# A change to a kernel

A Trainium2 kernel in raw Bass. Each change is traced through the code before it is run; then its result is given, and at the end why.

## The inputs

From the reference program:

~~~python
kernel_name = 'mk_early_fusion_embed_d1_tok_img2048_r4_a52673'
~~~

The reference program's inputs, by name, type and shape:

~~~text
x: float32 [16, 64, 64, 2]
x_txt: int32 [16, 128]
L0_tok_A: float32 [64, 64, 64, 2]
L0_tok_B: float32 [64, 64, 2]
L0_tok_log_dt: float32 [64, 1]
L0_txt_catid_time_matrix: float32 [168, 512]
L0_attn_W_in: float32 [2192, 512]
L0_attn_conv_w: float32 [1152, 4]
L0_attn_conv_b: float32 [1152]
L0_attn_dt_bias: float32 [16]
L0_attn_A_log: float32 [16]
L0_attn_D: float32 [16]
L0_attn_norm_w: float32 [1024]
L0_attn_W_out: float32 [512, 1024]
L0_ffn_gate_weight: float32 [32, 512]
L0_ffn_gate_up_proj: float32 [32, 384, 512]
L0_ffn_down_proj: float32 [32, 512, 192]
L0_ffn_similarity: float32 [32, 32]
~~~

## The kernel

This version passes the check below. Parts that the changes do not touch are left out, as marked.

~~~python
import concourse.bass as bass
from concourse import mybir
from contextlib import ExitStack
FP32 = mybir.dt.float32
BF16 = mybir.dt.bfloat16
I32 = mybir.dt.int32
U32 = mybir.dt.uint32
ALU = mybir.AluOpType
ACT = mybir.ActivationFunctionType
AX = mybir.AxisListType
P = 128
class Scope:
    def __init__(self, nc, ctx, tag):
        self.nc, self.ctx, self.tag = nc, ctx, tag
    def sb(self, name, shape, dt=FP32):
        return self.ctx.enter_context(self.nc.sbuf_tensor(f"{self.tag}_{name}", shape, dt))
    def bank(self, name, shape):
        return self.ctx.enter_context(self.nc.psum_tensor(f"{self.tag}_{name}", shape, FP32))
    def sem(self, name):
        return self.ctx.enter_context(self.nc.semaphore(f"{self.tag}_{name}"))
class Chain:
    def __init__(self, engine, sem):
        self.engine, self.sem, self.n = engine, sem, 0
    def mark(self, ins):
        ins.then_inc(self.sem, 1)
        self.n += 1
        return self.n
    def wait(self, n=None):
        self.engine.wait_ge(self.sem, self.n if n is None else n)
    def step(self, ins):
        self.mark(ins)
        self.wait()
    def restart(self):
        self.wait()
        self.engine.sem_clear(self.sem)
        self.n = 0
def wait_before(engine, sem, count):
    if not isinstance(count, int) or count > 0:
        engine.wait_ge(sem, count)
TOK_H, TOK_N, TOK_C, TOK_L = 64, 64, 16, 512
GH = 4
GROUPS = 2
TOK_ITERS = TOK_H // (GH * GROUPS)
VCOLS = 64
UROWS = TOK_L // VCOLS
NEUMANN = 4
R_DA, R_DAT, R_DB, R_POW, R_OUT = 4, 5, 6, 7, 16
ROUNDS = 17
def build_tokens(nc, d_u, d_v, d_b, d_c, d_ldt, d_h1):
    with ExitStack() as ctx:
# ... lines 51 to 85 left out
        ACT_N = len(act_rounds)
        dve_rounds = [r for r in range(ROUNDS) if r not in (R_DA, R_DAT, R_OUT)]
        DVE_N = len(dve_rounds)
        def act_before(r):
            return sum(q < r for q in act_rounds)
        def dve_before(r):
            return sum(q < r for q in dve_rounds)
        with nc.Block() as block:
            @block.sync
            def _(sp):
                sp.dma_start(b_all[:], d_b).then_inc(params_in, 16)
                sp.dma_start(c_all[:], d_c).then_inc(params_in, 16)
                sp.dma_start(hdt[:], d_ldt).then_inc(params_in, 16)
                with sp.Fori(0, TOK_ITERS) as i:
                    sp.wait_ge(raw_used, i * GROUPS)
                    sp.dma_start(u_raw[:], d_u[:, bass.ds(i * (GROUPS * GH), GROUPS * GH), :]).then_inc(raw_in, 16)
                    sp.dma_start(v_raw[:], d_v[:, bass.ds(i * (GROUPS * GH), GROUPS * GH), :]).then_inc(raw_in, 16)
                for g in range(GROUPS):
                    sp.wait_ge(out_done[g], 16 * TOK_ITERS)
            @block.gpsimd
            def _(pool):
# ... lines 107 to 121 left out
                with pool.Fori(0, TOK_ITERS) as i:
                    pool.wait_ge(raw_in, i * 32 + 32)
                    for g in range(GROUPS):
# ... lines 125 to 131 left out
                        own.mark(nc.gpsimd.tensor_tensor(v_raw[:, g * GH:(g + 1) * GH, :], v_raw[:, g * GH:(g + 1) * GH, :], hd, ALU.mult))
                        own.wait(own.n - 1)
                        own.mark(nc.gpsimd.tensor_tensor(x[:, g], u_raw[:, g * GH:(g + 1) * GH, :], su, ALU.mult))
                        own.wait(own.n - 1)
                        own.mark(nc.gpsimd.tensor_tensor(xt[:, g], v_raw[:, g * GH:(g + 1) * GH, :], sv, ALU.mult))
                        own.wait(own.n)
                        pool.sem_inc(raw_used, 1)
                        nc.gpsimd.tensor_tensor(f[:, g], x[:, g], idb, ALU.add).then_inc(x_ready[g], 1)
# ... lines 140 to 214 left out
            def _(act):
                act.wait_ge(params_in, 48)
                act.wait_ge(consts, 8)
                nc.scalar.activation(hdt[:], hdt[:], ACT.Exp).then_inc(hdt_done, 1)
                act.wait_ge(hdt_done, 1)
                nc.scalar.mul(hdt[:], hdt[:], 0.5).then_inc(hdt_done, 1)
# ... lines 221 to 237 left out
D = 512
KD = D // P
SLOTS = 168
SEQ_TOK, SEQ_TXT = 64, 128
SEQ = SEQ_TOK + SEQ_TXT
BATCH = 16
D_IN = 1024
MI = D_IN // P
NH, HP, NS = 16, 64, 64
TAPS = 4
PAD = TAPS - 1
COL_Z, COL_X, COL_B = 0, D_IN, 2 * D_IN
COL_DT, COL_C = COL_B + NS, COL_B + NS + NH
PROJ = COL_C + NS
TB, TC = MI, MI + 1
EPS = 1e-5
E, TOPK, PRIM = 32, 8, 4
SEC = TOPK - PRIM
TOKENS = BATCH * SEQ
ROWS = TOKENS + P
XW = D + E
EXP_TILES = TOKENS // P
SLOT_COLS = E * EXP_TILES + 1
PAIRS = BATCH // 2
def row_chunks(n, size):
    return [(a, min(size, n - a)) for a in range(0, n, size)]
def build_table(nc, win, d_win, d_cat, d_ptab, d_ztab):
    parts = row_chunks(SLOTS, P)
    chunks = row_chunks(PROJ, D)
    with ExitStack() as ctx:
# ... lines 268 to 300 left out
        with nc.Block() as block:
            @block.sync
            def _(sp):
                for n, (a, k) in enumerate(parts):
                    sp.dma_start(cat[0:k, n], d_cat[a:a + k, :]).then_inc(cat_in, 16)
                sp.dma_start(win[:], d_win.rearrange("(k p) n -> p k n", p=P)).then_inc(win_in, 16)
                for n, (a, k) in enumerate(parts):
                    sp.wait_ge(probs_done, n + 1)
                    sp.dma_start(d_ptab[a:a + k, :], ex[0:k, n]).then_inc(stored, 16)
                for n, (a, k) in enumerate(parts):
                    sp.wait_ge(z_read, (n + 1) * len(chunks))
                    sp.dma_start(d_ztab[a:a + k, :], zt[0:k, n]).then_inc(stored, 16)
                sp.wait_ge(stored, 64)
            @block.gpsimd
            def _(pool):
                nc.gpsimd.memset(ident[:], 0.0).then_inc(consts, 1)
                nc.gpsimd.memset(mhalf[:], -0.5).then_inc(consts, 1)
                pool.wait_ge(consts, 2)
                nc.gpsimd.affine_select(out=ident[:], in_=ident[:], compare_op=ALU.not_equal, fill=1.0,
                                        base=0, pattern=[[-1, P]], channel_multiplier=1).then_inc(consts, 1)
                for n, (a, k) in enumerate(parts):
                    pool.wait_ge(ve_done, n + 1)
                    nc.gpsimd.tensor_tensor(rstd[0:k, n:n + 1], ve[0:k, n:n + 1], mhalf[0:k, n:n + 1],
                                            ALU.pow).then_inc(rstd_done, 1)
            @block.scalar
            def _(act):
                for n, (a, k) in enumerate(parts):
                    act.wait_ge(nmx_done, n + 1)
                    nc.scalar.activation(ex[0:k, n], cat[0:k, n], ACT.Exp, bias=nmx[0:k, n:n + 1],
                                         accum_out=sm[0:k, n:n + 1]).then_inc(ex_done, 1)
                for n, (a, k) in enumerate(parts):
                    act.wait_ge(t_done, n + 1)
                    nc.scalar.copy(xnt[:, :, a:a + k], (ps_t, ps_t2)[n][:, :, 0:k]).then_inc(xnt_done, 1)
            @block.vector
            def _(dve):
                own = Chain(dve, dve_own)
                for n, (a, k) in enumerate(parts):
                    dve.wait_ge(cat_in, 32)
                    nc.vector.tensor_reduce(nmx[0:k, n:n + 1], cat[0:k, n], AX.X, ALU.max, negate=True).then_inc(nmx_done, 1)
                for n, (a, k) in enumerate(parts):
                    dve.wait_ge(ex_done, n + 1)
# ... lines 342 to 376 left out
RING = 3
PROJ_TILES = ([(COL_B, NS + NH, TB), (COL_C, NS, TC)] + [(COL_X + m * P, P, m) for m in range(MI)]
              + [(COL_Z + m * P, P, m) for m in range(MI)])
CONV_TILES = [TB, TC] + list(range(MI))
N_PROJ, N_CONV = len(PROJ_TILES), len(CONV_TILES)
N_XT = 2 * 2 * 2
N_Y = 2 * MI // 2
N_WO = 3
USES_DVE = N_XT + N_Y + N_WO
USES = N_PROJ + USES_DVE
Q_ROWS, Q_EXP, Q_ONE_HOTS, Q_SIM = (3, 4, 5), 7, 13, 15
EARLY = 6
S0 = P
S1 = SEQ - S0
def build_layer(nc, win, macc, a):
    with ExitStack() as ctx:
# ... lines 393 to 425 left out
        dtn = s.sb("dtn", [NH, 2, SEQ])
# ... lines 427 to 429 left out
        m0 = s.sb("m0", [P, 2, NH, SEQ])
# ... lines 431 to 454 left out
        oh = s.sb("oh", [P, 3, TOPK, E])
# ... lines 456 to 462 left out
        pos = s.sb("pos", [P, 3, E])
        posk = s.sb("posk", [P, 3, TOPK])
# ... lines 465 to 497 left out
        nax_done = s.sem("nax_done")
        sp_done = s.sem("sp_done")
# ... lines 500 to 537 left out
        scat = s.sem("scat")
        dve_own = s.sem("dve_own")
        act_own = s.sem("act_own")
        N_PAR = 13
        with nc.Block() as block:
            @block.sync
            def _(sp):
# ... lines 545 to 556 left out
                def load_tokens(i):
                    src = bass.AP(a["h1"].tensor, i * (2 * TOK_H * VCOLS),
                                  [[VCOLS, P], [TOK_C * TOK_H * VCOLS, UROWS], [1, VCOLS]])
                    sp.dma_start(hin[:].rearrange("p (i j) -> p i j", j=VCOLS), src).then_inc(tok_in, 16)
                def store_rows(k):
                    sp.wait_ge(x2_done, k * 3 + 3)
                    for b in range(2):
                        sp.dma_start(a["out"][bass.ds(k * (2 * SEQ) + b * SEQ, SEQ_TOK), :],
                                     hres[b * SEQ_TOK:(b + 1) * SEQ_TOK, 0]).then_inc(h_out, 16)
                        sp.dma_start(a["out"][bass.ds(k * (2 * SEQ) + b * SEQ + SEQ_TOK, SEQ_TXT), :],
                                     hres[:, 1 + b]).then_inc(h_out, 16)
                def store_routed(k):
                    sp.wait_ge(mk_done, k + 1)
                    for b in range(2):
                        sp.dma_start(a["xg"][bass.ds(k * (2 * SEQ) + b * SEQ, SEQ_TOK), :],
                                     x2[b * SEQ_TOK:(b + 1) * SEQ_TOK, 0]).then_inc(x2_out, 16)
                        sp.dma_start(a["xg"][bass.ds(k * (2 * SEQ) + b * SEQ + SEQ_TOK, SEQ_TXT), :],
                                     x2[:, 1 + b]).then_inc(x2_out, 16)
                def pair(i, first=False, last=False):
                    if not first:
                        store_rows(i - 1)
                    sp.wait_ge(td_in_done, i + 1)
                    sp.dma_start(a["cum"].rearrange("b h t -> h b t"), td_in[0:NH]).then_inc(cum_out, 16)
                    sp.wait_ge(cum_out, i * 16 + 16)
                    for b in range(2):
                        sp.dma_start(m0[:, b], a["cum"][b:b + 1].rearrange("b h t -> b (h t)").to_broadcast([P, NH * SEQ]).rearrange("p (h t) -> p h t", h=NH)).then_inc(cum_in, 16)
                        sp.dma_start(m1[:, b], a["cum"][b:b + 1, :, S0:SEQ].to_broadcast([S1, NH, S1])).then_inc(cum_in, 16)
                    if not first:
                        store_routed(i - 1)
                    if not last:
                        sp.wait_ge(xn_done, i + 1)
                        sp.wait_ge(hin_copied, i + 1)
                        load_tokens(i + 1)
# ... lines 590 to 595 left out
                store_routed(PAIRS - 1)
                sp.wait_ge(h_out, PAIRS * 64)
                sp.wait_ge(x2_out, PAIRS * 64)
            @block.gpsimd
            def _(pool):
# ... lines 601 to 633 left out
                def gather_rows(dst, table, index, b, sem):
                    off = bass.IndirectOffsetOnAxis(ap=index[:, b:b + 1], axis=0)
                    pool.indirect_dma_start(out=dst, out_offset=None, in_=a[table], in_offset=off,
                                            bounds_check=SLOTS - 1).then_inc(sem, 16)
                def next_tokens(i):
                    own.step(nc.gpsimd.tensor_copy(txt_n[:], txt[:, bass.ds(i * 2, 2)]))
                    wait_before(pool, ring_pe, i * USES - USES_DVE)
                    own.step(nc.gpsimd.tensor_tensor(txt_z[:], txt_n[:], zero_i[:], ALU.add))
                    for b in range(2):
                        gather_rows(zt[:, b], "ztab", txt_z, b, gat_z)
                    pool.wait_ge(ve_done, i + 1)
                    nc.gpsimd.tensor_tensor(rstd1[:], ve1[:], mhalf[:, 0:1], ALU.pow).then_inc(rstd_done, 1)
                def fill_lists(k):
                    pool.wait_ge(slot_done, k + 1)
                    own.step(nc.gpsimd.tensor_tensor(slotf[:], posk[:], on[:], ALU.add))
                    own.step(nc.gpsimd.tensor_copy(slot[:], slotf[:]))
                    for j in range(3):
                        for c in range(TOPK):
                            pool.indirect_dma_start(
                                out=a["slots"], out_offset=bass.IndirectOffsetOnAxis(ap=slot[:, j, c:c + 1], axis=0),
                                in_=toki[:, j:j + 1], in_offset=None,
                                bounds_check=P * SLOT_COLS - 1, oob_is_err=False).then_inc(scat, 16)
                def pair(i, first=False, last=False):
                    own.mark(nc.gpsimd.tensor_copy(txt_p[:], txt[:, bass.ds(i * 2, 2)]))
                    wait_before(pool, h_out, i * 64)
                    pool.wait_ge(tok_in, i * 16 + 16)
                    nc.gpsimd.tensor_tensor(hres[:, 0], hin[:], ones[:, 0:1].to_broadcast([P, D]), ALU.mult).then_inc(hin_copied, 1)
                    own.wait()
                    for b in range(2):
                        gather_rows(hres[:, 1 + b], "ptab", txt_p, b, gat_p)
                    if not first:
                        fill_lists(i - 1)
                    if not last:
                        next_tokens(i + 1)
                    pool.wait_ge(ssv_done, i + 1)
                    nc.gpsimd.tensor_tensor(rr[:], ssv[:], mhalf[:], ALU.pow).then_inc(rr_done, 1)
                    pool.wait_ge(ve2_done, i + 1)
                    nc.gpsimd.tensor_tensor(rstd[:], ve[:], mhalf[:], ALU.pow).then_inc(rstd2_done, 1)
                    own.restart()
                next_tokens(0)
                pair(0, first=True)
                with pool.Fori(1, PAIRS - 1) as i:
                    pair(i)
                pair(PAIRS - 1, last=True)
                fill_lists(PAIRS - 1)
                pool.wait_ge(scat, PAIRS * 3 * TOPK * 16)
            @block.scalar
            def _(act):
                act.wait_ge(par_in, N_PAR * 16)
                nc.scalar.activation(ea[:], ea[:], ACT.Exp).then_inc(w_done, 1)
                own = Chain(act, act_own)
                def routed_rows(k, j):
                    act.wait_ge(x2tr_done, k * 3 + j + 1)
                    nc.scalar.copy(x2t[:, j % 2], ps_tr[:]).then_inc(x2t_done, 1)
                def router_exp(k):
                    act.wait_ge(lgs_done, k + 1)
                    nc.scalar.activation(lg[:], lg[:], ACT.Exp).then_inc(lge_done, 1)
                def one_hots(k):
                    act.wait_ge(oht_pe, k + 1)
                    nc.scalar.copy(oht, ps_q[:]).then_inc(oht_done, 1)
                def projected(i, q):
                    act.wait_ge(ring_pe, i * USES + q + 1)
                    return ring[q % RING][:, 0:2 * SEQ].rearrange("p (b t) -> p b t", b=2)
                def z_silu(i, n):
                    nc.scalar.activation(zs[:, n], projected(i, 2 + MI + n), ACT.Silu).then_inc(ring_act, 1)
                def x_silu(i, n):
                    m = CONV_TILES[n]
                    k = P if m < MI else NS
                    act.wait_ge(conv_done, i * N_CONV + n + 1)
                    nc.scalar.activation(xa[0:k, m], xa[0:k, m], ACT.Silu).then_inc(silu_done, 1)
                def pair(i, first=False):
                    act.wait_ge(tr_done, i + 1)
                    nc.scalar.copy(xnt[:], ps_tr[:]).then_inc(xnt_done, 1)
                    for q in range(2 + MI):
                        _, w, m = PROJ_TILES[q]
                        k = min(w, P) if m < MI else NS
                        bank = projected(i, q)
                        if m == TB:
                            nc.scalar.copy(dtr[:], bank[NS:NS + NH]).then_inc(dtr_done, 1)
                        nc.scalar.copy(xr[0:k, m, :, PAD:PAD + SEQ], bank[0:k])
                        nc.scalar.activation(xa[0:k, m], bank[0:k], ACT.Identity, bias=cb[0:k, m:m + 1],
                                             scale=cw[0:k, m, TAPS - 1:TAPS]).then_inc(ring_act, 1)
                        if q == 3:
                            act.wait_ge(nax_done, i + 1)
                            own.step(nc.scalar.activation(dtn[:], dtn[:], ACT.Exp))
                            nc.scalar.activation(dtn[:], dtn[:], ACT.Ln, bias=1.0).then_inc(sp_done, 1)
                        if not first and q in Q_ROWS:
                            routed_rows(i - 1, Q_ROWS.index(q))
                        if not first and q == Q_EXP:
                            router_exp(i - 1)
                    for n in range(EARLY):
                        z_silu(i, n)
                        if not first and 2 + MI + n == Q_ONE_HOTS:
                            one_hots(i - 1)
                        x_silu(i, n)
                    for n in range(EARLY, MI):
                        z_silu(i, n)
                    act.wait_ge(cum_in, i * 64 + 64)
                    act.wait_ge(td_done, i + 1)
                    for b in range(2):
                        for h in range(NH):
                            nc.scalar.activation(m0[:, b, h], m0[:, b, h], ACT.Exp, bias=td[:, b, 0, h:h + 1], scale=-1.0)
                            last = nc.scalar.activation(m1[:, b, h], m1[:, b, h], ACT.Exp, bias=td[0:S1, b, 1, h:h + 1], scale=-1.0)
                        last.then_inc(e_done, 1)
                    for n in range(EARLY, N_CONV):
                        x_silu(i, n)
                    act.wait_ge(y_done, i * 2 + 2)
                    nc.scalar.activation(xa[:, 0:MI].rearrange("p m b t -> p m (b t)"), yb[:], ACT.Square).then_inc(sq_done, 1)
                    act.wait_ge(ss_done, i + 1)
                    nc.scalar.copy(ss_row[:], ps_c[0:1, 0:3 * P]).then_inc(row_done, 1)
                    own.restart()
# ... lines 745 to 752 left out
            def _(pe):
# ... lines 754 to 756 left out
                def ring_wait(i, u):
                    v = u - RING
                    if v < 0:
                        if not isinstance(i, int) or i > 0:
                            use = max(w for w in range(USES) if w % RING == u % RING)
                            pe.wait_ge(ring_dve, i * USES_DVE + (use + 1 - USES))
                    elif v < N_PROJ:
                        pe.wait_ge(ring_act, i * N_PROJ + v + 1)
                    else:
                        pe.wait_ge(ring_dve, i * USES_DVE + v - N_PROJ + 1)
                def routed_rows(k, j):
                    pe.wait_ge(x2_done, k * 3 + j + 1)
                    for t in range(KD):
                        last = tr(ps_tr[:, t], x2[:, j, t * P:(t + 1) * P], ident[:])
                    last.then_inc(x2tr_done, 1)
                def router_logits(k, j):
                    if j == 0:
                        pe.wait_ge(ssv_done, k + 1)
                    pe.wait_ge(x2t_done, k * 3 + j + 1)
                    for t in range(KD):
                        last = mm(ps_g[:, 0, j * E:(j + 1) * E], x2t[:, j % 2, t], gate[:, t], start=t == 0, stop=t == KD - 1)
                    last.then_inc(lg_pe, 1)
                def one_hots(k):
                    pe.wait_ge(oh_done, k + 1)
                    for j in range(3):
                        last = tr(ps_q[:, j], oh[:, j, PRIM:TOPK].rearrange("p k e -> p (k e)"), ident[:])
                    last.then_inc(oht_pe, 1)
                def similarities(k):
                    pe.wait_ge(oht_done, k + 1)
                    for j in range(3):
                        last = mm(ps_q[:, j], oht[:, j], sim4[:], start=True, stop=True)
                    last.then_inc(sim_pe, 1)
                def places(k):
                    pe.wait_ge(mk_done, k + 1)
                    for j in range(3):
                        mm(ps_pos[:, j], lower[:], mk[:, j], start=True, stop=False)
                        for q in range(j):
                            mm(ps_pos[:, j], ones_b[:], mk[:, q], start=False, stop=False)
                        last = mm(ps_pos[:, j], ones_b[:], macc[:], start=False, stop=True)
                    last.then_inc(pos_pe, 1)
                def pair(i, first=False):
                    pe.wait_ge(xn_done, i + 1)
                    for t in range(KD):
                        last = tr(ps_tr[:, t], xn[:, t * P:(t + 1) * P], ident[:])
                    last.then_inc(tr_done, 1)
                    pe.wait_ge(xnt_done, i + 1)
                    for q, (col, w, m) in enumerate(PROJ_TILES):
                        ring_wait(i, q)
                        if q == 9:
                            pe.wait_ge(td_in_done, i + 1)
                        bank = ring[q % RING][0:w, 0:2 * SEQ].rearrange("p (b t) -> p b t", b=2)
                        for t in range(KD):
                            mm(bank[:, :, 0:SEQ_TOK], win[:, t, col:col + w],
                               xnt[:, t].rearrange("p (b t) -> p b t", b=2), start=t == 0, stop=t == KD - 1)
                        if q == 0:
                            pe.wait_ge(gat_z, i * 32 + 32)
                        for b in range(2):
                            last = tr(bank[:, b, SEQ_TOK:SEQ], zt[:, b, col:col + w], ident[:])
                        last.then_inc(ring_pe, 1)
                        if q == 9:
                            for b in range(2):
                                tr(ps_tr[:, 0, b * 48:(b + 1) * 48], td_in[:, b, 0:S0], ident[0:48, 0:48])
                                last = tr(ps_tr[0:S1, 1, b * 48:(b + 1) * 48], td_in[:, b, S0:SEQ], ident[0:48, 0:48])
                            last.then_inc(td_tr, 1)
                        if not first and q - 1 in Q_ROWS:
                            router_logits(i - 1, Q_ROWS.index(q - 1))
                        if not first and q in Q_ROWS:
                            routed_rows(i - 1, Q_ROWS.index(q))
                        if not first and q == Q_ONE_HOTS:
                            one_hots(i - 1)
                        if not first and q == Q_SIM:
                            similarities(i - 1)
                    pe.wait_ge(silu_done, i * N_CONV + 2)
# ... lines 830 to 834 left out
                    def x_transposes(half, u):
                        for b in range(2):
                            for part, (t0, n) in enumerate(((0, S0), (S0, S1))):
                                if part == 0:
                                    ring_wait(i, u)
                                    ring_wait(i, u + 1)
                                for m in range(4):
                                    last = tr(ring[u % RING][0:n, m * P:(m + 1) * P], xa[:, half * 4 + m, b, t0:t0 + n], ident[:])
                                last.then_inc(ring_pe, 1)
                                u += 1
                        return u
# ... lines 846 to 889 left out
                for j in range(3):
                    routed_rows(PAIRS - 1, j)
                    router_logits(PAIRS - 1, j)
                one_hots(PAIRS - 1)
                similarities(PAIRS - 1)
                places(PAIRS - 1)
            @block.vector
            def _(dve):
                v = nc.vector
                own = Chain(dve, dve_own)
                dve.wait_ge(par_in, N_PAR * 16)
                dve.wait_ge(consts, 1)
                v.tensor_tensor(wout[:], wout[:], nw[:].unsqueeze(2).to_broadcast([P, MI, D]), ALU.mult).then_inc(w_done, 1)
                dve.wait_ge(w_done, 2)
                pk = prod.rearrange("p (j k e) -> p (j k) e", k=TOPK, e=E)
                ohk = oh[:].rearrange("p j k e -> p (j k) e")
                def new_tokens(i):
                    dve.wait_ge(tok_in, i * 16 + 16)
                    own.step(v.bn_stats(st[:], hin[:]))
                    own.step(v.bn_aggr(mv1[:], st[:]))
                    v.tensor_scalar(ve1[:], mv1[:, 1:2], EPS, None, ALU.add).then_inc(ve_done, 1)
                def norm_tokens(i):
                    dve.wait_ge(rstd_done, i + 1)
                    wait_before(dve, tr_done, i)
                    v.tensor_scalar(xn[:], hin[:], mv1[:, 0:1], rstd1[:], ALU.subtract, ALU.mult).then_inc(xn_done, 1)
                def routed_rows(k):
                    dve.wait_ge(rstd2_done, k + 1)
                    wait_before(dve, x2_out, k * 64)
                    for j in range(3):
                        v.tensor_scalar(x2[:, j, 0:D], hres[:, j], mv[:, j, 0:1], rstd[:, j:j + 1], ALU.subtract, ALU.mult).then_inc(x2_done, 1)
                def router_choices(k):
                    dve.wait_ge(lg_pe, k * 3 + 3)
                    lgp = ps_g[:, 0, 0:3 * E].rearrange("p (j e) -> p j e", e=E)
                    own.step(v.tensor_reduce(mx[:], lgp, AX.X, ALU.max))
                    v.tensor_tensor(lg[:], lgp, mx[:].unsqueeze(2).to_broadcast([P, 3, E]), ALU.subtract).then_inc(lgs_done, 1)
                    dve.wait_ge(lge_done, k + 1)
                    own.step(v.tensor_reduce(sm[:], lg[:], AX.X, ALU.add))
                    own.step(v.reciprocal(sm[:], sm[:]))
                    own.step(v.tensor_tensor(lg[:], lg[:], sm[:].unsqueeze(2).to_broadcast([P, 3, E]), ALU.mult))
                    for j in range(3):
                        own.step(v.max(top[:, j], lg[:, j]))
                        own.mark(v.max_index(topi[:, j], top[:, j], lg[:, j]))
                    own.step(v.tensor_reduce(sm[:], top[:], AX.X, ALU.add))
                    own.step(v.tensor_copy(topf[:], topi[:]))
                    own.step(v.tensor_scalar(sm[:], sm[:], 1e-12, None, ALU.max))
                    own.step(v.reciprocal(sm[:], sm[:]))
                    own.step(v.tensor_tensor(wts[:], top[:], sm[:].unsqueeze(2).to_broadcast([P, 3, TOPK]), ALU.mult))
                    iot = iota_e[:].unsqueeze(1).to_broadcast([P, 3 * TOPK, E])
                    v.tensor_tensor(oh[:].rearrange("p j k e -> p (j k) e"), iot,
                                    topf[:].rearrange("p j k -> p (j k)").unsqueeze(2).to_broadcast([P, 3 * TOPK, E]),
                                    ALU.is_equal).then_inc(oh_done, 1)
                    dve.wait_ge(oh_done, k + 1)
                def router_weights(k):
                    dve.wait_ge(sim_pe, k + 1)
                    own.step(v.tensor_copy(simr.rearrange("p j k e -> p j (k e)"), ps_q[:]))
                    pr = prod[:, 0:SEC * PRIM * E].rearrange("p (a b e) -> p a b e", a=SEC, b=PRIM)
                    for j in range(3):
                        own.step(v.tensor_tensor(pr, simr[:, j].unsqueeze(2).to_broadcast([P, SEC, PRIM, E]),
                                                 oh[:, j, 0:PRIM].unsqueeze(1).to_broadcast([P, SEC, PRIM, E]), ALU.mult))
                        own.step(v.tensor_reduce(sims[:, j], pr, AX.X, ALU.add))
                    own.step(v.tensor_reduce(best[:], sims[:], AX.X, ALU.max))
                    own.step(v.tensor_tensor(take[:], sims[:], best[:].unsqueeze(3).to_broadcast([P, 3, SEC, PRIM]), ALU.is_equal))
                    own.step(v.tensor_scalar(rem[:], best[:], 0.5, None, ALU.is_ge))
                    own.step(v.tensor_scalar(on[:, :, PRIM:TOPK], rem[:], -1.0, 1.0, ALU.mult, ALU.add))
                    for q in range(PRIM):
                        own.step(v.tensor_tensor(take[:, :, :, q], take[:, :, :, q], rem[:], ALU.mult))
                        own.step(v.tensor_tensor(rem[:], rem[:], take[:, :, :, q], ALU.subtract))
                    own.step(v.tensor_tensor(take[:], take[:], wts[:, :, PRIM:TOPK].unsqueeze(3).to_broadcast([P, 3, SEC, PRIM]), ALU.mult))
                    own.step(v.tensor_reduce(moved[:], take[:].rearrange("p j s q -> p j q s"), AX.X, ALU.add))
                    own.step(v.tensor_tensor(wts[:, :, 0:PRIM], wts[:, :, 0:PRIM], moved[:], ALU.add))
                    own.step(v.tensor_tensor(wts[:, :, PRIM:TOPK], wts[:, :, PRIM:TOPK], on[:, :, PRIM:TOPK], ALU.mult))
                    own.step(v.tensor_scalar(on[:], wts[:], 0.0, None, ALU.is_gt))
                    def per_choice(vals):
                        return vals.rearrange("p j k -> p (j k)").unsqueeze(2).to_broadcast([P, 3 * TOPK, E])
                    own.step(v.tensor_tensor(pk, ohk, per_choice(wts[:]), ALU.mult))
                    own.step(v.tensor_reduce(x2[:, :, D:XW], prod.rearrange("p (j k e) -> p j e k", k=TOPK, e=E), AX.X, ALU.add))
                    v.tensor_scalar(mk[:], x2[:, :, D:XW], 0.0, None, ALU.is_gt).then_inc(mk_done, 1)
                def router_places(k):
                    dve.wait_ge(pos_pe, k + 1)
                    dve.wait_ge(mk_done, k + 1)
                    own.step(v.tensor_copy(pos[:], ps_pos[:]))
                    for j in range(3):
                        own.step(v.tensor_tensor(macc[:], macc[:], mk[:, j], ALU.add))
                    for j in range(3):
                        own.step(v.tensor_tensor(pk[:, j * TOPK:(j + 1) * TOPK], oh[:, j], pos[:, j].unsqueeze(1).to_broadcast([P, TOPK, E]), ALU.mult))
                    own.step(v.tensor_reduce(posk[:].rearrange("p j k -> p (j k)"), pk, AX.X, ALU.add))
                    wait_before(dve, scat, k * (3 * TOPK * 16))
                    own.step(v.tensor_copy(posi[:], posk[:]))
                    own.step(v.tensor_scalar(posi[:], posi[:], 7, None, ALU.arith_shift_right))
                    own.step(v.tensor_copy(hif[:], posi[:]))
                    own.step(v.tensor_scalar(posk[:], posk[:], float(SLOT_COLS), None, ALU.mult))
                    own.step(v.scalar_tensor_tensor(posk[:], hif[:], -float(P * SLOT_COLS - 1), posk[:], ALU.mult, ALU.add))
                    own.step(v.scalar_tensor_tensor(posk[:], topf[:], float(EXP_TILES), posk[:], ALU.mult, ALU.add))
                    own.mark(v.tensor_copy(toki[:], tokf[:]))
                    v.tensor_scalar(on[:], on[:], -1.0e6, 1.0e6, ALU.mult, ALU.add).then_inc(slot_done, 1)
                    own.step(v.tensor_scalar(tokf[:], tokf[:], float(2 * SEQ), None, ALU.add))
                def pair(i, first=False, last=False):
                    if not first:
                        routed_rows(i - 1)
                    dve.wait_ge(dtr_done, i + 1)
                    own.step(v.tensor_scalar(dtr[:], dtr[:], dtb[:], None, ALU.add))
                    own.step(v.tensor_scalar(dtn[:], dtr[:], -1.0, None, ALU.mult))
                    v.tensor_tensor(dtn[:], dtn[:], dtr[:], ALU.min).then_inc(nax_done, 1)
                    dve.wait_ge(nax_done, i + 1)
                    def conv(n0):
                        for k in reversed(range(TAPS - 1)):
                            for n in (n0, n0 + 1):
                                m = CONV_TILES[n]
                                r = P if m < MI else NS
                                src = xr[0:r, m, :, k:k + SEQ]
                                if k < TAPS - 2:
                                    own.wait(own.n if (k, n) == (0, n0 + 1) else own.n - 1)
                                ins = v.scalar_tensor_tensor(xa[0:r, m], src, cw[0:r, m, k:k + 1], xa[0:r, m], ALU.mult, ALU.add)
                                if k == 0:
                                    ins.then_inc(conv_done, 1)
                                else:
                                    own.mark(ins)
                    dve.wait_ge(ring_act, i * N_PROJ + 2)
                    conv(0)
                    dve.wait_ge(sp_done, i + 1)
                    own.step(v.scalar_tensor_tensor(td_in[32:48], dtr[:], 0.0, dtn[:], ALU.max, ALU.add))
                    own.step(v.tensor_scalar(dtr[:], td_in[32:48], ea[:], None, ALU.mult))
                    for b in range(2):
                        step = v.tensor_tensor_scan(td_in[0:NH, b], ones[0:NH], dtr[:, b], 0.0, ALU.mult, ALU.add)
                    step.then_inc(td_in_done, 1)
                    if not first:
                        router_choices(i - 1)
                    for n in range(2, EARLY, 2):
                        dve.wait_ge(ring_act, i * N_PROJ + n + 2)
# ... lines 1019 to 1026 left out
                    v.tensor_tensor(gm[0:S1, :, SEQ:SEQ + S1], ps_g[0:S1, :, SEQ:SEQ + S1],
                                    mask[0:S1, 0:S1].unsqueeze(1).to_broadcast([S1, 2, S1]), ALU.mult).then_inc(gm_done, 1)
                    def x_dt(half, u):
                        for b in range(2):
                            for part, n in enumerate((S0, S1)):
                                dve.wait_ge(ring_pe, i * USES + u + 1)
                                dts = td[0:n, b, part, 32 + half * 8:40 + half * 8].unsqueeze(2).to_broadcast([n, 8, HP])
                                v.tensor_tensor(xdt[0:n, b, part, half * 512:(half + 1) * 512].rearrange("p (h c) -> p h c", c=HP),
                                                ring[u % RING][0:n].rearrange("p (h c) -> p h c", c=HP), dts, ALU.mult).then_inc(ring_dve, 1)
                                u += 1
                        return u
# ... lines 1038 to 1043 left out
                    for b in range(2):
                        dve.wait_ge(e_done, i * 2 + b + 1)
                        v.scalar_tensor_tensor(m0[:, b], m0[:, b], 1.0, gm[:, b, 0:SEQ].unsqueeze(1).to_broadcast([P, NH, SEQ]),
                                               ALU.min, ALU.mult)
                        v.scalar_tensor_tensor(m1[:, b], m1[:, b], 1.0, gm[0:S1, b, SEQ:SEQ + S1].unsqueeze(1).to_broadcast([S1, NH, S1]),
                                               ALU.min, ALU.mult).then_inc(m_done, 1)
                        if b == 0:
                            u = x_dt(1, u)
                    if not first:
                        router_places(i - 1)
                    if not last:
                        new_tokens(i + 1)
                    for b in range(2):
                        for m2 in range(MI // 2):
                            dve.wait_ge(ring_pe, i * USES + u + 1)
                            for m in (2 * m2, 2 * m2 + 1):
# ... lines 1060 to 1063 left out
                            u += 1
                        dve.wait_ge(ring_dve, i * USES_DVE + u - N_PROJ)
                        v.tensor_tensor(yb[:, :, b * SEQ_TOK:(b + 1) * SEQ_TOK], xr[:, 0:MI, b, PAD:PAD + SEQ_TOK],
                                        zs[:, :, b, 0:SEQ_TOK], ALU.mult)
                        v.tensor_tensor(yb[:, :, (1 + b) * P:(2 + b) * P], xr[:, 0:MI, b, PAD + SEQ_TOK:PAD + SEQ],
                                        zs[:, :, b, SEQ_TOK:SEQ], ALU.mult).then_inc(y_done, 1)
                    dve.wait_ge(cols_done, i + 1)
                    v.tensor_scalar(ssv[:], ps_c[:, 3 * P:3 * P + 3], 1.0 / D_IN, EPS, ALU.mult, ALU.add).then_inc(ssv_done, 1)
                    if not last:
                        norm_tokens(i + 1)
                    dve.wait_ge(rr_done, i + 1)
                    dve.wait_ge(gat_p, i * 32 + 32)
                    dve.wait_ge(hin_copied, i + 1)
                    for j in range(3):
                        dve.wait_ge(ring_pe, i * USES + u + 1)
                        v.scalar_tensor_tensor(hres[:, j], ring[u % RING][:], rr[:, j:j + 1], hres[:, j], ALU.mult, ALU.add).then_inc(ring_dve, 1)
                        dve.wait_ge(ring_dve, i * USES_DVE + u - N_PROJ + 1)
                        own.mark(v.bn_stats(st[:], hres[:, j]))
                        own.wait()
                        own.step(v.bn_aggr(mv[:, j], st[:]))
                        u += 1
# ... lines 1085 to 1087 left out
                norm_tokens(0)
                pair(0, first=True)
                with dve.Fori(1, PAIRS - 1) as i:
                    pair(i)
                pair(PAIRS - 1, last=True)
                routed_rows(PAIRS - 1)
                router_choices(PAIRS - 1)
                router_weights(PAIRS - 1)
                router_places(PAIRS - 1)
                own.restart()
FF = 192
FH = FF // 2
ENTRIES = 256
F_COL, F_W, F_RING, F_CW = range(4)
W_RING = 4
W_DMAS = 2
assert TOKENS * TOPK // P + E + 4 <= ENTRIES
def build_tile_table(nc, macc, tab, thr, iters, d_tab):
    with ExitStack() as ctx:
# ... lines 1107 to 1132 left out
            def _(pool):
                nc.gpsimd.memset(ones_b[:], 1.0).then_inc(made, 1)
                nc.gpsimd.memset(one[:], 1.0).then_inc(made, 1)
                nc.gpsimd.iota(gf[:], pattern=[[P, 2]], base=-1, channel_multiplier=1,
                               allow_small_or_imprecise_dtypes=True).then_inc(made, 1)
            @block.tensor
            def _(pe):
                pe.wait_ge(made, 3)
                nc.tensor.matmul(ps[:], ones_b[:], macc[:], start=True, stop=True).then_inc(counted, 1)
# ... lines 1142 to 1176 left out
            def _(sp):
                sp.wait_ge(ready, 1)
                with nc.allow_non_contiguous_dma("1024 words of the tile table"):
                    for q in range(4):
                        sp.dma_start(d_tab[q:q + 1, :].rearrange("o (a p) -> p (o a)", p=P), fi[:, q]).then_inc(table_out, 16)
                sp.wait_ge(table_out, 64)
                sp.dma_start(tab[:], d_tab.rearrange("(o q) t -> o q t", o=1)).then_inc(table_in, 16)
                sp.wait_ge(table_in, 16)
# ... lines 1185 to 1220 left out
        def entry(eng, field, t, hi):
            return eng.value_load(tab[0:1, field, bass.ds(t, 1)], min_val=0, max_val=hi)
# ... lines 1223 to 1250 left out
                def gather(t, n):
                    col = entry(pool, F_COL, t, SLOT_COLS - 1)
                    own.step(nc.gpsimd.tensor_copy(idx_g[n][:], slots[:, bass.ds(col, 1)]))
                    pool.indirect_dma_start(out=xg[n][:], out_offset=None, in_=a["xg"],
                                            in_offset=bass.IndirectOffsetOnAxis(ap=idx_g[n][:, 0:1], axis=0),
                                            bounds_check=ROWS - 1).then_inc(gathered[n], 16)
                def scatter(t, n, y_count):
                    col = entry(pool, F_COL, t, SLOT_COLS - 1)
                    own.step(nc.gpsimd.tensor_copy(idx_t[:], slots[:, bass.ds(col, 1)]))
                    pool.wait_ge(y_dve, y_count)
                    own.step(nc.gpsimd.tensor_tensor(idx_s[n][:], idx_t[:], zero_i[:], ALU.add))
                    pool.indirect_dma_start(out=a["out"], out_offset=bass.IndirectOffsetOnAxis(ap=idx_s[n][:, 0:1], axis=0),
                                            in_=yy[n][:], in_offset=None, bounds_check=ROWS - 1,
                                            compute_op=ALU.add).then_inc(added[n], 16)
# ... lines 1265 to 1284 left out
            def _(act):
                iters_r = act.value_load(iters[0:1, 0:1], min_val=1, max_val=ENTRIES // 2 - 2)
                act.wait_ge(t_pe, 1)
                nc.scalar.copy(xt[0][:], ps_xt[:]).then_inc(xt_act, 1)
                with act.Fori(0, iters_r) as i:
                    for n in range(2):
                        act.wait_ge(up_pe, i * 2 + n + 1)
                        nc.scalar.activation(sl[n][:], ps_gu[n][:, 0:FF], ACT.Silu).then_inc(sl_act, 1)
                        act.wait_ge(t_pe, i * 2 + n + 2)
                        nc.scalar.copy(xt[1 - n][:], ps_xt[:]).then_inc(xt_act, 1)
# ... lines 1295 to 1322 left out
                def down(t, ht_count):
                    r = entry(pe, F_RING, t, W_RING - 1)
                    pe.wait_ge(ht_dve, ht_count)
                    for q in range(2):
                        last = mm(ps_y[:], ht[:, q], wd[:, bass.ds(r * 2 + q, 1)].rearrange("p o n -> p (o n)"), start=q == 0, stop=q == 1)
                    last.then_inc(down_pe, 1)
# ... lines 1329 to 1347 left out
INPUTS = ("tok_u", "tok_v", "tok_b", "tok_c", "tok_ldt", "win", "cat", "wout", "nw", "gate", "cw", "cb", "dcol",
          "dtb", "alog", "txt", "sim", "wgu", "wd")
def build(nc, a):
    def scratch(name, shape, dt=FP32):
        a[name] = nc.dram_tensor(f"scratch_{name}", shape, dt, kind="Internal").ap()
# ... lines 1353 to 1360 left out
    with nc.sbuf_tensor("macc", [P, E], BF16) as macc:
        with nc.sbuf_tensor("win_sb", [P, KD, PROJ], FP32) as win:
            build_table(nc, win, a["win"], a["cat"], a["ptab"], a["ztab"])
            build_layer(nc, win, macc, a)
        with (nc.sbuf_tensor("tile_tab", [1, 4, ENTRIES], I32) as tab, nc.sbuf_tensor("room", [1, E], I32) as thr,
              nc.sbuf_tensor("iters", [1, 1], I32) as iters):
            build_tile_table(nc, macc, tab, thr, iters, a["tab"])
            build_experts(nc, tab, thr, iters, a)
def kernel(**inputs):
# ... lines 1370 to 1373 left out
    def embedding(re, im):
        m = np.concatenate([np.concatenate([re, im], 2), np.concatenate([im, re], 2)], 1)
        return m.transpose(1, 0, 2)
# ... lines 1377 to 1388 left out
    arrays = {
# ... lines 1390 to 1393 left out
        "tok_ldt": np.tile(x["L0_tok_log_dt"].reshape(1, TOK_H), (P, 1)),
# ... lines 1395 to 1410 left out
    for name in INPUTS:
        v = np.ascontiguousarray(arrays[name])
        fed[f"in_{name}"] = v
        aps[name] = nc.dram_tensor(f"in_{name}", v.shape, mybir.dt.from_np(v.dtype), kind="ExternalInput").ap()
    aps["out"] = nc.dram_tensor("out_h", (ROWS, D), FP32, kind="ExternalOutput").ap()
# ... lines 1416 to 1419 left out
~~~

## The check

Each version is built for the chip and then run in the instruction-level simulator with its race detector on. The run must end, and the outputs must be finite and agree with the reference within bounds. A version can fail by a data race, a semaphore race, a deadlock, NaN or inf, wrong values, a read of memory that it has not written, or a refusal by the build. The simulator fills memory that was never written with NaN and refuses most reads of bytes that still belong to an earlier tile. The race detector takes semaphore waits and drains, with what follows from them, as order. Queue order serves between TensorE's matmuls and transposes, except in the row-tile case below; on another engine it does not order a compute instruction's write after an earlier compute instruction's read, whatever the distance. It also counts as data races, when nothing orders them, two engines on one PSUM bank and 32-partition quadrant, reads included; two matmuls from different row tiles of one tiling mode into one bank and quadrant; and two Pool instructions in which different Q7 cores both read or both write the same 16 partitions, the cores being counted from each operand's start partition. A wait on an engine's compute instruction covers its earlier compute instructions. Most reads of SBUF or PSUM bytes last written under another tensor's name are refused, padding included.

## Change 1, to the kernel above

~~~diff
--- before.py
+++ after.py
@@ -661,14 +661,14 @@
                     own.wait()
                     for b in range(2):
                         gather_rows(hres[:, 1 + b], "ptab", txt_p, b, gat_p)
-                    if not first:
-                        fill_lists(i - 1)
                     if not last:
                         next_tokens(i + 1)
                     pool.wait_ge(ssv_done, i + 1)
                     nc.gpsimd.tensor_tensor(rr[:], ssv[:], mhalf[:], ALU.pow).then_inc(rr_done, 1)
                     pool.wait_ge(ve2_done, i + 1)
                     nc.gpsimd.tensor_tensor(rstd[:], ve[:], mhalf[:], ALU.pow).then_inc(rstd2_done, 1)
+                    if not first:
+                        fill_lists(i - 1)
                     own.restart()
                 next_tokens(0)
                 pair(0, first=True)
@@ -713,14 +713,15 @@
                         nc.scalar.copy(xr[0:k, m, :, PAD:PAD + SEQ], bank[0:k])
                         nc.scalar.activation(xa[0:k, m], bank[0:k], ACT.Identity, bias=cb[0:k, m:m + 1],
                                              scale=cw[0:k, m, TAPS - 1:TAPS]).then_inc(ring_act, 1)
-                        if q == 3:
-                            act.wait_ge(nax_done, i + 1)
-                            own.step(nc.scalar.activation(dtn[:], dtn[:], ACT.Exp))
-                            nc.scalar.activation(dtn[:], dtn[:], ACT.Ln, bias=1.0).then_inc(sp_done, 1)
                         if not first and q in Q_ROWS:
                             routed_rows(i - 1, Q_ROWS.index(q))
-                        if not first and q == Q_EXP:
-                            router_exp(i - 1)
+                        if q == Q_EXP:
+                            act.wait_ge(nax_done, i + 1)
+                            own.mark(nc.scalar.activation(dtn[:], dtn[:], ACT.Exp))
+                            if not first:
+                                router_exp(i - 1)
+                            own.wait()
+                            nc.scalar.activation(dtn[:], dtn[:], ACT.Ln, bias=1.0).then_inc(sp_done, 1)
                     for n in range(EARLY):
                         z_silu(i, n)
                         if not first and 2 + MI + n == Q_ONE_HOTS:
@@ -802,7 +803,7 @@
                     pe.wait_ge(xnt_done, i + 1)
                     for q, (col, w, m) in enumerate(PROJ_TILES):
                         ring_wait(i, q)
-                        if q == 9:
+                        if q == Q_ONE_HOTS:
                             pe.wait_ge(td_in_done, i + 1)
                         bank = ring[q % RING][0:w, 0:2 * SEQ].rearrange("p (b t) -> p b t", b=2)
                         for t in range(KD):
@@ -813,7 +814,7 @@
                         for b in range(2):
                             last = tr(bank[:, b, SEQ_TOK:SEQ], zt[:, b, col:col + w], ident[:])
                         last.then_inc(ring_pe, 1)
-                        if q == 9:
+                        if q == Q_ONE_HOTS:
                             for b in range(2):
                                 tr(ps_tr[:, 0, b * 48:(b + 1) * 48], td_in[:, b, 0:S0], ident[0:48, 0:48])
                                 last = tr(ps_tr[0:S1, 1, b * 48:(b + 1) * 48], td_in[:, b, S0:SEQ], ident[0:48, 0:48])
@@ -901,6 +902,7 @@
                 dve.wait_ge(consts, 1)
                 v.tensor_tensor(wout[:], wout[:], nw[:].unsqueeze(2).to_broadcast([P, MI, D]), ALU.mult).then_inc(w_done, 1)
                 dve.wait_ge(w_done, 2)
+                pp = m0[:].rearrange("p b h t -> p (b h t)")[:, 0:3 * TOPK * E].rearrange("p (j e) -> p j e", e=E)
                 pk = prod.rearrange("p (j k e) -> p (j k) e", k=TOPK, e=E)
                 ohk = oh[:].rearrange("p j k e -> p (j k) e")
                 def new_tokens(i):
@@ -917,11 +919,12 @@
                     wait_before(dve, x2_out, k * 64)
                     for j in range(3):
                         v.tensor_scalar(x2[:, j, 0:D], hres[:, j], mv[:, j, 0:1], rstd[:, j:j + 1], ALU.subtract, ALU.mult).then_inc(x2_done, 1)
-                def router_choices(k):
+                def router_logits(k):
                     dve.wait_ge(lg_pe, k * 3 + 3)
                     lgp = ps_g[:, 0, 0:3 * E].rearrange("p (j e) -> p j e", e=E)
                     own.step(v.tensor_reduce(mx[:], lgp, AX.X, ALU.max))
                     v.tensor_tensor(lg[:], lgp, mx[:].unsqueeze(2).to_broadcast([P, 3, E]), ALU.subtract).then_inc(lgs_done, 1)
+                def router_choices(k):
                     dve.wait_ge(lge_done, k + 1)
                     own.step(v.tensor_reduce(sm[:], lg[:], AX.X, ALU.add))
                     own.step(v.reciprocal(sm[:], sm[:]))
@@ -940,6 +943,7 @@
                                     ALU.is_equal).then_inc(oh_done, 1)
                     dve.wait_ge(oh_done, k + 1)
                 def router_weights(k):
+                    wait_before(dve, scat, k * (3 * TOPK * 16))
                     dve.wait_ge(sim_pe, k + 1)
                     own.step(v.tensor_copy(simr.rearrange("p j k e -> p j (k e)"), ps_q[:]))
                     pr = prod[:, 0:SEC * PRIM * E].rearrange("p (a b e) -> p a b e", a=SEC, b=PRIM)
@@ -971,9 +975,8 @@
                     for j in range(3):
                         own.step(v.tensor_tensor(macc[:], macc[:], mk[:, j], ALU.add))
                     for j in range(3):
-                        own.step(v.tensor_tensor(pk[:, j * TOPK:(j + 1) * TOPK], oh[:, j], pos[:, j].unsqueeze(1).to_broadcast([P, TOPK, E]), ALU.mult))
-                    own.step(v.tensor_reduce(posk[:].rearrange("p j k -> p (j k)"), pk, AX.X, ALU.add))
-                    wait_before(dve, scat, k * (3 * TOPK * 16))
+                        own.step(v.tensor_tensor(pp[:, j * TOPK:(j + 1) * TOPK], oh[:, j], pos[:, j].unsqueeze(1).to_broadcast([P, TOPK, E]), ALU.mult))
+                    own.step(v.tensor_reduce(posk[:].rearrange("p j k -> p (j k)"), pp, AX.X, ALU.add))
                     own.step(v.tensor_copy(posi[:], posk[:]))
                     own.step(v.tensor_scalar(posi[:], posi[:], 7, None, ALU.arith_shift_right))
                     own.step(v.tensor_copy(hif[:], posi[:]))
@@ -1006,6 +1009,8 @@
                                     own.mark(ins)
                     dve.wait_ge(ring_act, i * N_PROJ + 2)
                     conv(0)
+                    if not first:
+                        router_logits(i - 1)
                     dve.wait_ge(sp_done, i + 1)
                     own.step(v.scalar_tensor_tensor(td_in[32:48], dtr[:], 0.0, dtn[:], ALU.max, ALU.add))
                     own.step(v.tensor_scalar(dtr[:], td_in[32:48], ea[:], None, ALU.mult))
@@ -1049,8 +1054,6 @@
                                                ALU.min, ALU.mult).then_inc(m_done, 1)
                         if b == 0:
                             u = x_dt(1, u)
-                    if not first:
-                        router_places(i - 1)
                     if not last:
                         new_tokens(i + 1)
                     for b in range(2):
@@ -1067,6 +1070,8 @@
                                         zs[:, :, b, 0:SEQ_TOK], ALU.mult)
                         v.tensor_tensor(yb[:, :, (1 + b) * P:(2 + b) * P], xr[:, 0:MI, b, PAD + SEQ_TOK:PAD + SEQ],
                                         zs[:, :, b, SEQ_TOK:SEQ], ALU.mult).then_inc(y_done, 1)
+                    if not first:
+                        router_places(i - 1)
                     dve.wait_ge(cols_done, i + 1)
                     v.tensor_scalar(ssv[:], ps_c[:, 3 * P:3 * P + 3], 1.0 / D_IN, EPS, ALU.mult, ALU.add).then_inc(ssv_done, 1)
                     if not last:
@@ -1091,6 +1096,7 @@
                     pair(i)
                 pair(PAIRS - 1, last=True)
                 routed_rows(PAIRS - 1)
+                router_logits(PAIRS - 1)
                 router_choices(PAIRS - 1)
                 router_weights(PAIRS - 1)
                 router_places(PAIRS - 1)
~~~

### Trace

**Step 1, the diff hunk by hunk.**
- Pool `pair`: `fill_lists(i - 1)` moves from before `next_tokens(i + 1)` to after `rstd2_done`. Touches slotf, slot, posk, on, toki, scat, slot_done.
- ACT `pair`: softplus Exp/Ln on dtn moves from q == 3 to q == 7, with `router_exp` between the two. Touches nax_done, lgs_done, lge_done, act_own, sp_done.
- PE `pair` (two hunks): the `td_in_done` wait and the td transposes into ps_tr move from q == 9 to q == 13.
- DVE: new view `pp` of m0.
- DVE: `router_choices` splits; `router_logits` is its head (ps_g, mx, lg, lgs_done).
- DVE: the `scat` wait moves from `router_places` to the top of `router_weights`.
- DVE: `router_places` writes `pp` instead of `pk`.
- DVE `pair`: `router_logits(i - 1)` after `conv(0)`; `router_places(i - 1)` after y_done. The tail gains `router_logits(PAIRS - 1)`.

**Step 2, Pool order.** In pair i, `next_tokens(i + 1)` now runs without first waiting for slot_done.
Its writes: txt_z is overwritten after `ring_pe` reaches i*USES + 18, and PE passed `gat_z` in that span, so the old index gathers and the zt reads are over. rstd1 follows `ve_done` ≥ i + 2, which is after DVE's `norm_tokens(i)`.
rr follows ssv_done and rstd follows ve2_done; DVE's `routed_rows(i - 1)` read rstd earlier in its queue, and the wait covers it.
At the next pair, txt_p is rewritten. Is the ptab gather done? DVE waits `gat_p` before ve2_done, and Pool still waits ve2_done. `own.restart()` comes after the moved steps, which all wait. Closed.

**Step 3, can the late fill deadlock?** `fill_lists(i - 1)` needs slot_done ≥ i, given in DVE pair i before ssv_done, which Pool already waited for. DVE's `routed_rows(i)` needs rstd2_done ≥ i + 1, incremented before the fill. Nothing waits on the fill until `router_weights(i)` in pair i + 1, with scat ≥ i*384, the fills 0..i-1, just issued at the end of Pool pair i. Trip i = 1: k = 0, the wait is for 0. Tail: k = 7, 2688 = 7*384, fills 0..6; the last fill brings 8*384, Pool's final count. No cycle.

**Step 4, do on, posk, slot and toki survive?** Fill k-1 now runs at the end of Pool pair k. `on[:, :, PRIM:TOPK]` is first rewritten in `router_weights(k)`, after `wait_before(dve, scat, k * (3 * TOPK * 16))`. Scatters are issued after the `own.step` that reads posk and on, so scat covers those reads. posk and toki are rewritten in `router_places(k)`, later in the same queue. slot is rewritten only after slot_done k + 1, behind the same wait. The moved wait is needed earlier because of `on`, and it stands there.

**Step 5, the ACT/DVE/PE ring in pair i.** DVE now stops at `lg_pe` ≥ 3i before td_in_done. PE gives the third lg_pe at q = 6, after x2t_done from ACT at q = 5. ACT waits for DVE nowhere in q = 0..6: only ring_pe and x2tr_done. PE's x2_done and ssv_done come earlier in DVE.
At q = 7, ACT wants nax_done (given before `conv(0)`) and lgs_done (given in `router_logits`, before DVE waits sp_done). Then sp_done, then td_in_done.
PE at q = 13 needs ring_act i*18 + 11, which is `z_silu(0)`, and td_in_done; neither needs q = 13. ACT before `z_silu(3)` runs x_silu 0..2, which needs `conv(2)`, after `router_choices`, which needs lge_done from q = 7. one_hots at q = 13 needs oh_done from `router_choices`. similarities at q = 15 needs oht_done, after `z_silu(3)`, which needs only ring_pe 14. No cycle. In the first pair the routed parts drop out and Exp, wait, Ln remain.

**Step 6, Exp to Ln.** `own.mark` on Exp, then `own.wait()` to the current count before Ln; `router_exp` does not use own. dtn is ordered.

**Step 7, ps_tr and ps_g.** td transposes at q = 13 follow ACT's last read of ps_tr, because PE waited x2t_done in `router_logits(.., 2)` at q = 6. Its DVE read is in left-out lines; td_tr is still incremented before one_hots can block. The hidden lines follow `conv` calls needing ring_act 4 and 6, so a td_tr wait there is reachable.
ps_g: does PE write the gm products while DVE reads logits? PE waits silu_done i*10 + 2, and ACT's x_silu comes after `router_exp`, which waited lgs_done. Ordered.

**Step 8, pp in m0.** m0 is FP32 [128, 2, 16, 192]; 768 elements are four heads of b = 0. [P, 24, 32] matches pk's shape, and the three multiplies of eight rows fill all 24 before the reduce, under m0's own name. DVE SBUF operands start at partition 0, legal.
PE reads of m0: DVE has waited ring_pe for every m2 of both b before y_done, so the products that read m0 are complete (y_products' body is not fully printed). ACT's exponentials ended at e_done; DVE's own in-place product is ordered through m_done and those ring_pe waits.
The next writer is the cum DMA in SP pair i + 1, after `sp.wait_ge(td_in_done, i + 1)` with the next index. That DVE instruction follows pp's reduce, and every pp step waits. At the tail nobody reloads m0. This closes.

**Step 9, router_places in its new place.** It waits pos_pe and mk_done. oh and topf are next rewritten by `router_choices(i)` in pair i + 1; mk and macc are read by PE's next places only after a later mk_done. Avoiding prod matters if prod shares bytes with something ACT squares after y_done; the new code does not touch prod there.
ps_pos is now read while PE may be on the column sums in ps_c. Whether the two share a bank sits in left-out allocation lines; with three ring banks, ps_tr, ps_q, ps_g and ps_c, an eighth bank remains for ps_pos. Not shown, so not a finding.

**Step 10, removed separators on DVE.** In pair 7 nothing now lies between the m products and the y loop. The y loop waits ring_pe from PE products that needed m_done, so earlier DVE work is covered. new_tokens rewrites st, mv1 and ve1: their prior readers were stepped, covered by xn_done's chain, or waited through rstd_done. In `router_choices`, sm's earlier readers were stepped. `router_logits` overwrites lg and mx, whose last readers were followed by own.step, with max_index covered by the next step. The tail calls `router_logits` before `router_choices`, matching ACT's lgs_done need.

**Step 11, weighing.** No fault is found. The riskiest new access is pp over m0, closed before by the ring_pe waits of the y loop and after by SP's td_in_done wait. The remaining doubt is the unseen bank layout and hidden calls. The forecast is that it passes.

Verdict before the run: it passes the check (chance of passing: 86 in 100).

### Result

The version passed the check.

## Why change 1 passed

A near version failed with a data race:

~~~text
RaceCondition: Single-core race (core 0)
WRITE(lay_on) without proper synchronization with prior op READ(lay_on) which is Pool instruction #155, but this WRITE is only synchronized with Pool instructions through #154.
Prior Instruction I-1388 :  PL TensorTensor wait:S[lay_slot_done]>=R[Pool_Pool___fori_1328_i_snap_1331] out=[dt.float32@lay_slotf_set:[[24, 128], [1, 24]]] in=[dt.float32@lay_posk_set:[[24, 128], [1, 24]], dt.float32@lay_on_set:[[24, 128], [1, 24]]] op=AluOpType.add  update:S[lay_pool_own]++1
[cut]
~~~

From that version to this one:

~~~diff
--- before.py
+++ after.py
@@ -944,4 +944,5 @@
                     dve.wait_ge(oh_done, k + 1)
                 def router_weights(k):
+                    wait_before(dve, scat, k * (3 * TOPK * 16))
                     dve.wait_ge(sim_pe, k + 1)
                     own.step(v.tensor_copy(simr.rearrange("p j k e -> p j (k e)"), ps_q[:]))
@@ -962,5 +963,4 @@
                     own.step(v.tensor_tensor(wts[:, :, 0:PRIM], wts[:, :, 0:PRIM], moved[:], ALU.add))
                     own.step(v.tensor_tensor(wts[:, :, PRIM:TOPK], wts[:, :, PRIM:TOPK], on[:, :, PRIM:TOPK], ALU.mult))
-                    wait_before(dve, scat, k * (3 * TOPK * 16))
                     own.step(v.tensor_scalar(on[:], wts[:], 0.0, None, ALU.is_gt))
                     def per_choice(vals):
~~~

The change most easily breaks at `on`. `fill_lists(i - 1)` now runs at the end of Pool's pair, so its `slotf` add, which reads `posk` and `on`, can still be pending when the vector engine starts `router_weights` in the next pair. The first write of `on` there is `own.step(v.tensor_scalar(on[:, :, PRIM:TOPK], rem[:], -1.0, 1.0, ALU.mult, ALU.add))`.

What keeps it right is `wait_before(dve, scat, k * (3 * TOPK * 16))` at the top of `router_weights`. The scatters are issued after `own.step` on that add, so k*384 on `scat` implies that fills 0 to k-1 have read `on`.

The near version had the same wait lower, just before `v.tensor_scalar(on[:], wts[:], 0.0, None, ALU.is_gt)`. That covers the full rewrite but not the earlier write of the `PRIM:TOPK` part. Its message names a WRITE of `lay_on` against the READ by the Pool add into `lay_slotf`, synchronized only through Pool #154 where #155 was needed. The writing instruction is cut from the message; the `PRIM:TOPK` write is the only write of `on` in `router_weights` that the moved line newly precedes.

The rule, that a write after another engine's read needs a wait covering that read, comes from the check and the message.

On a chip. No chip run of this version is shown, and a pass in the simulator leaves that open.

The trace in hindsight. The forecast was right. Step 4 decided it: it names the first rewrite of `on[:, :, PRIM:TOPK]` and the `scat` wait ahead of it, the place where the near version raced.

Step 10's phrase "In pair 7 nothing now lies between the m products and the y loop" holds: `x_dt(1, u)` stands inside the product loop, before b = 1's products, and `new_tokens` is skipped in pair 7.

Recounted: 3*8*16 = 384, 7*384 = 2688, 24*32 = 768 = 4*192.

Steps 7, 8 and 9 rested partly on left-out lines (the `td_tr` wait, `y_products`, the bank layout); the pass settles these for the simulator.

To carry over. When a consumer on another engine is moved later, find the first write, partial slices included, to each buffer it reads, and check that the completion wait stands before that write rather than before the last full rewrite.
